# A change to a kernel

A Trainium2 kernel in raw Bass. Each change is traced through the code before it is run; then its result is given, and at the end why.

## The inputs

From the reference program:

~~~python
kernel_name = 'mk_seq_preln_d2_jaxref_r8_cf7c97'
~~~

The reference program's inputs, by name, type and shape:

~~~text
L0_attn_hidden_states: float32 [1, 1024, 512]
L0_attn_in_proj_w: float32 [10304, 512]
L0_attn_conv_weight: float32 [6144, 4]
L0_attn_conv_bias: float32 [6144]
L0_attn_dt_bias: float32 [64]
L0_attn_A_log: float32 [64]
L0_attn_D: float32 [64]
L0_attn_norm_weight: float32 [4096]
L0_attn_out_proj_w: float32 [512, 4096]
L0_ffn_gate_qweight: int32 [64, 1376]
L0_ffn_gate_scales: float32 [4, 1376]
L0_ffn_gate_qzeros: int32 [4, 172]
L0_ffn_gate_g_idx: int32 [512]
L0_ffn_up_qweight: int32 [64, 1376]
L0_ffn_up_scales: float32 [4, 1376]
L0_ffn_up_qzeros: int32 [4, 172]
L0_ffn_up_g_idx: int32 [512]
L0_ffn_down_qweight: int32 [172, 512]
L0_ffn_down_scales: float32 [10, 512]
L0_ffn_down_qzeros: int32 [10, 64]
L0_ffn_down_g_idx: int32 [1376]
L1_attn_Wq: float32 [512, 16, 32]
L1_attn_bq: float32 [16, 32]
L1_attn_Wk: float32 [512, 16, 8]
L1_attn_bk: float32 [16, 8]
L1_attn_Wv: float32 [512, 16, 8]
L1_attn_bv: float32 [16, 8]
L1_ffn_W_base: float32 [512, 512]
L1_ffn_b_base: float32 [512]
L1_ffn_W_router: float32 [8, 512]
L1_ffn_A: float32 [8, 16, 512]
L1_ffn_B: float32 [8, 512, 16]
~~~

## The kernel

This version passes the check below. Parts that the changes do not touch are left out, as marked.

~~~python
from contextlib import ExitStack
import math
import numpy as np
import concourse.bass as bass
from concourse import mybir
F32 = mybir.dt.float32
F32R = mybir.dt.float32r
BF16 = mybir.dt.bfloat16
I32 = mybir.dt.int32
U32 = mybir.dt.uint32
ALU = mybir.AluOpType
ACT = mybir.ActivationFunctionType
AX = mybir.AxisListType
P = 128
L = 1024
D = 512
KT = D // P
HALF = L // 2
NC = L // P
CH = NC // 2
H = 64
HD = 64
G = 8
HG = H // G
GW = HG * HD
NS = 128
TAPS = 4
TILES = GW // P + 2
TB, TC = TILES - 2, TILES - 1
WT = TILES + KT + GW // P
RAW = 4
# ... lines 32 to 40 left out
GU = D // GRP
GD = INTER // GRP
NI = NT * P
# ... lines 44 to 46 left out
NGI = 2 * D // P
NGD = NI // P
# ... lines 49 to 51 left out
def wait(eng, sem, count):
    if isinstance(count, int) and count <= 0:
        return
    eng.wait_ge(sem, count)
# ... lines 56 to 64 left out
        last = pe.matmul(out, lhs(k)[1], rhs(k)[0], start=False, stop=(k == k_tiles - 1))
    return last
def mixer(nc, io, ctx, up, x_res, ident, xn_hi, xn_lo, mean_var2, rstd2, q_prep):
# ... lines 68 to 74 left out
    w_raw = sb("w_raw", [P, RAW, 512])
# ... lines 76 to 81 left out
    norm_w = sb("norm_scale", [P, G, GW // P])
    halo = sb("halo", [P, TILES, TAPS - 1])
# ... lines 84 to 108 left out
    d_g = sb("d_g", [P, GW // P])
    tri = sb("tri_mask", [P, P])
    d_b = sb("d_cols", [P, G * (GW // P)])
# ... lines 112 to 118 left out
    g_rstd = sb("g_rstd", [P, 2])
    xnt = em[:, :, 0:D]
    gate = (gate_first, gate_second)
    w_dt = e_cum
# ... lines 123 to 129 stand in the diff
    s_ident, s_const = sem("s_ident"), sem("s_const")
    s_raw = [sem(f"s_raw{i}") for i in range(RAW)]
    s_graw = sem("s_graw")
    s_dl = [sem("s_dl0"), sem("s_dl1")]
# ... lines 134 to 141 left out
    s_xt, s_gb, s_d, s_prj, s_gate, s_ss, s_out, s_inter, s_intra, s_stn = (
        sem(f"pe_{k}") for k in ("xt", "gb", "d", "prj", "gate", "ss", "out", "inter", "intra", "stn"))
    s_xs, s_e, s_ec, s_cin, s_xc, s_sg, s_zhi, s_sq, s_whi = (
        sem(f"act_{k}") for k in ("xs", "e", "ec", "cin", "xc", "sg", "zhi", "sq", "whi"))
    s_head = sem("ve_head")
    s_gm, s_m, s_tap, s_zlo, s_res, s_t, s_y, s_z, s_stu, s_v, s_wloo = (
        sem(f"ve_{k}") for k in ("gm", "m", "tap", "zlo", "res", "t", "y", "z", "stu", "v", "wloo"))
    s_xdt, s_xw, s_xd, s_std, s_txd, s_rs, s_wlo, s_sum = (
        sem(f"pool_{k}") for k in ("xdt", "xw", "xd", "std", "txd", "rs", "wlo", "sum"))
    MADE_IN = [(0, 1), (2, 3), (4,), (5,)]
    TAPPED = [TAPS, 2 * (TAPS - 1)]
    def tapped(g, hf, j):
        return (g * 2 + hf) * TILES * TAPPED[0] + (g * TILES + hf * j) * (TAPPED[1] - TAPPED[0]) + j * TAPPED[0]
    def hi_of(w):
        return wc_hi[:, w, :] if w < TILES else wr_hi[:, w - TILES, :]
    def lo_of(w):
        return wc_lo[:, w, :] if w < TILES else wr_lo[:, w - TILES, :]
    def k_part(a, k):
        return a[:, k * P:(k + 1) * P]
    ROWS_IN = {4: (0, 1), 5: (2, 3), 6: (4,), 7: (5,)}
    p_row = [p_tile, p_d1, p_tile, p_d1, p_tile, p_tile, p_d1, p_y]
    def rows_in(last, c):
# ... lines 164 to 178 stand in the diff
        if w < 0:
            g, w = g - 1, w + WT
        if w in VE_LO:
# ... lines 182 to 188 stand in the diff
        return w_raw[:, w % RAW, :]
    def raw_ready(eng, g, w):
        if is_zero(g) and TILES <= w < TILES + KT:
            eng.wait_ge(s_graw, 16 * KT)
        else:
            loads = g * len(range(w % RAW, WT, RAW)) + w // RAW + (1 if is_zero(g) and w < TILES else 0)
            eng.wait_ge(s_raw[w % RAW], 16 * loads)
    def half_cols(hf):
        return slice(hf * HALF, (hf + 1) * HALF)
    def conv_tiles(g, last, c):
        def made(c):
            if last and c >= CH:
                return []
            half = 2 * g + c // CH + 1
            return [(half * TILES + j, g + c // CH, j, 1 - c // CH) for j in MADE_IN[c % CH]]
        return (made(c - 1)[1:] if c % CH else []), made(c)[:1], made(c)[1:]
# ... lines 205 to 234 left out
    def sync(sp):
# ... lines 236 to 243 left out
        sp.dma_start(norm_w[:], io["norm_w"]).then_inc(s_const, 16)
# ... lines 245 to 250 left out
        def load_w(g, w):
# ... lines 252 to 255 left out
            split, count = lo_count(g, before)
            wait(sp, split, at(sp, count))
            sp.dma_start(w_raw[:, w % RAW, :], w_rows[bass.ds(row, P), :]).then_inc(s_raw[w % RAW], 16)
# ... lines 259 to 309 left out
            sp.dma_start(q_prep["gi_gu"], q_index_f[:, 0:NGI]).then_inc(s_q_out, 16)
            sp.dma_start(q_prep["gi_d"], q_index_f[:, NGI:]).then_inc(s_q_out, 16)
        def tables():
            sp.wait_ge(s_q_out, 16 * (2 * PART + 4))
# ... lines 314 to 320 stand in the diff
            for w in range(TILES + KT, WT):
                load_w(g, w)
        out_weights(0)
        group(0, False)
# ... lines 325 to 329 left out
    def gpsimd(pool):
        def small_operands():
# ... lines 332 to 334 left out
            pool.tensor_tensor(q_rest, q_raw, q_parts[0], ALU.subtract).then_inc(s_q_op, 1)
# ... lines 336 to 338 left out
            pool.tensor_tensor(q_rest, q_rest, q_parts[1], ALU.subtract).then_inc(s_q_op, 1)
            pool.wait_ge(s_q_op, 4)
            pool.tensor_copy(q_parts[2], q_rest).then_inc(s_q_op, 1)
        def group(g, last):
            for c in range(NC):
# ... lines 344 to 356 left out
                if c < NC - 1:
                    wait(pool, s_stn, st)
                    pool.tensor_tensor(by_head(x_w[:]), by_head(xs[:]), heads(DTW, c), ALU.mult)\
                        .then_inc(s_xw, 1)
                wait(pool, s_intra, n)
                pool.tensor_tensor(by_head(x_dt[:]), by_head(xs[:]), heads(DT, c), ALU.mult)\
                    .then_inc(s_xdt, 1)
                wait(pool, s_y, n)
                pool.tensor_tensor(by_tile(x_d[:]), xbc[:, 0:GW // P, c * P:(c + 1) * P], by_col(d_g[:]), ALU.mult)\
                    .then_inc(s_xd, 1)
                splits = () if last else SPLIT_IN.get(c, ())
                for w in splits:
                    if w in POOL_LO:
# ... lines 370 to 383 stand in the diff
                    up.zeros(pool)
        def sum_squares(m):
            pool.wait_ge(s_sq, m + 1)
            pool.tensor_tensor(squares[:, 0:2 * P], squares[:, 0:2 * P], squares[:, 2 * P:4 * P], ALU.add)\
# ... lines 388 to 393 left out
        def norm(m, slot):
            pool.wait_ge(s_v, m + 1)
            pool.tensor_tensor(g_rstd[:, slot:slot + 1], ssv[:, slot:slot + 1], m_half[:], ALU.pow).then_inc(s_rs, 1)
        def w_rest(g, w):
# ... lines 398 to 419 stand in the diff
    def scalar(act):
        def w_round(g, w):
            raw_ready(act, g, w)
            if w < TILES + KT:
                act.activation(hi_of(w), raw_of(g, w), ACT.Copy).then_inc(s_whi, 1)
            else:
                k = w - TILES - KT
                act.activation(hi_of(w), w_raw[:, w % RAW, :], ACT.Copy, scale=norm_w[:, bass.ds(g, 1), k])\
                    .then_inc(s_whi, 1)
        def tile_in(T, g, j, bank=None):
            p = bank_of(j) if bank is None else bank
            act.wait_ge(s_prj, T + 1)
            wait(act, s_xc, T - 1)
            act.activation(conv[:, j % 2, :], p[:], ACT.Identity, bias=conv_w[:, bass.ds(g, 1), j, TAPS],
                           scale=conv_w[:, bass.ds(g, 1), j, TAPS - 1]).then_inc(s_cin, 1)
        def tile_silu(T, g, j, hf):
            act.wait_ge(s_tap, tapped(g, hf, j) + TAPPED[hf])
            act.activation(xbc[:, j, half_cols(hf)], conv[:, j % 2, :], ACT.Silu).then_inc(s_xc, 1)
        def z_round(m, p):
            act.wait_ge(s_z, m + 1)
            wait(act, s_out, m)
            act.activation(zt_hi[:].rearrange("p k t -> p (k t)"), p[:], ACT.Copy).then_inc(s_zhi, 1)
# ... lines 442 to 445 left out
        def gate_silu(T, j, hf, p=p_gate):
            act.wait_ge(s_gate, T + 1)
            act.activation(gate[hf][:, j, :], p[:], ACT.Silu).then_inc(s_sg, 1)
# ... lines 449 to 464 stand in the diff
                    act.activation(em[:, c % 2, k * 512:(k + 1) * 512], p[:], ACT.Exp).then_inc(s_e, 1)
                if c > 0:
# ... lines 467 to 505 stand in the diff
        act.activation(t_e, t_v, ACT.Abs).then_inc(dt_ac, 1)
        act.wait_ge(dt_ac, 1)
        act.activation(t_e, t_e, ACT.Exp, scale=-1.0).then_inc(dt_ac, 1)
# ... lines 509 to 512 left out
        act.activation(t_rem, t_r, ACT.Exp, scale=-1.0).then_inc(dt_ac, 1)
        tile_in(0, 0, 0, p_tile)
        tile_in(1, 0, 1, p_d1)
        gate_silu(0, 0, 0)
        gate_silu(1, 1, 0, p_in)
        act.wait_ge(dt_tp, 3)
        act.activation(by_half(dtw_t), transposed(p_gb), ACT.Exp).then_inc(dt_ac, 1)
        act.activation(by_half(etot_t), transposed(p_d0), ACT.Exp).then_inc(dt_ac, 1)
        for j in range(TILES):
            tile_silu(j, 0, j, 0)
            if j == 0:
                gate_silu(2, 2, 0, p_x)
            if j + 2 < TILES:
                tile_in(j + 2, 0, j + 2, (p_tile, p_d1)[j % 2])
        gate_silu(3, 3, 0)
        group(0, False)
# ... lines 529 to 535 stand in the diff
    def vector(ve):
        def tile_taps(T, g, j, hf, steps, bank=None):
            p = bank_of(j) if bank is None else bank
            s = j % 2
            base = tapped(g, hf, j)
            for k in steps:
                if k == 0:
                    ve.wait_ge(s_cin, T + 1)
                wait(ve, s_tap, base + k)
                if k < TAPS - 1:
                    tap = TAPS - 2 - k
                    sh = TAPS - 1 - tap
                    ve.scalar_tensor_tensor(out=conv[:, s, sh:], in0=p[:, 0:HALF - sh],
                                            scalar=conv_w[:, bass.ds(g, 1), j, tap],
                                            in1=conv[:, s, sh:], op0=ALU.mult, op1=ALU.add).then_inc(s_tap, 1)
                elif hf == 0:
                    ve.tensor_copy(halo[:, j, :], p[:, HALF - TAPS + 1:]).then_inc(s_tap, 1)
                else:
                    tap = k - TAPS + 1
                    sh = TAPS - 1 - tap
# ... lines 556 to 562 stand in the diff
                .then_inc(s_v, 1)
        def z_rest(m, p):
# ... lines 565 to 571 stand in the diff
            ve.scalar_tensor_tensor(out=x_res[:, c, :], in0=p[:], scalar=g_rstd[:, c % 2:c % 2 + 1],
                                    in1=x_res[:, c, :], op0=ALU.mult, op1=ALU.add).then_inc(s_res, 1)
        def w_rest(g, w):
            ve.wait_ge(s_whi, hi_count(g, w))
            raw, hi, lo = w_raw[:, w % RAW, :], hi_of(w).bitcast(F32), lo_of(w)
            if w < TILES + KT:
                ve.tensor_tensor(lo, raw, hi, ALU.subtract).then_inc(s_wloo, 1)
            else:
                ve.scalar_tensor_tensor(out=lo, in0=raw, scalar=norm_w[:, bass.ds(g, 1), w - TILES - KT],
                                        in1=hi, op0=ALU.mult, op1=ALU.subtract).then_inc(s_wloo, 1)
        def row_stats(k):
            ve.wait_ge(s_res, (G - 1) * NC + k + 1)
            ve.bn_stats(stats[:, k, :], x_res[:, k, :]).then_inc(l2_st, 1)
            ve.wait_ge(l2_st, k + 1)
            ve.bn_aggr(mean_var2[:, k, :], stats[:, k, :]).then_inc(l2_var, 1)
            ve.wait_ge(l2_var, 2 * k + 1)
            ve.tensor_scalar(rstd2[:, k:k + 1], mean_var2[:, k, 1:2], EPS, None, ALU.add).then_inc(l2_var, 1)
        def row_norm(k):
            ve.wait_ge(l2_rs, k + 1)
            wait(ve, l2_tr, k - 1)
            ve.tensor_scalar(up.rows[:, k % 2, :], x_res[:, k, :], mean_var2[:, k, 0:1], rstd2[:, k:k + 1],
                             ALU.subtract, ALU.mult).then_inc(l2_xn, 1)
        def row_rest(k):
            ve.wait_ge(l2_hi, k + 1)
            ve.tensor_tensor(xn_lo[:, :, k * P:(k + 1) * P], p_row[k][:].rearrange("p (k t) -> p k t", k=KT),
                             xn_hi[:, :, k * P:(k + 1) * P].bitcast(F32), ALU.subtract).then_inc(l2_lo, 1)
# ... lines 598 to 606 left out
        def group_index():
            index = ((slice(0, NGI), GU), (slice(NGI, NGI + NGD), GD))
# ... lines 609 to 614 left out
            for cols, groups in index:
                ve.tensor_scalar(q_index_f[:, cols], q_index_f[:, cols], 0.0, float(groups - 1), ALU.max, ALU.min)\
                    .then_inc(s_q_i, 1)
        def group(g, last):
            wait(ve, s_xd, g * NC)
            for k, a in enumerate((dt_t, dtw_t, etot_t)):
                ve.tensor_scalar(head_g[:, k, :, :], a[:, :, bass.ds(g * HG, HG)], 1.0, None, ALU.mult)\
                    .then_inc(s_head, 1)
            ve.tensor_scalar(d_g[:], d_b[:, bass.ds(g * (GW // P), GW // P)], 1.0, None, ALU.mult).then_inc(s_head, 1)
            for c in range(NC):
# ... lines 625 to 638 stand in the diff
                for k in range(2):
                    ve.wait_ge(s_e, 2 * n + k + 1)
                    m = em[:, c % 2, k * 512:(k + 1) * 512].rearrange("p (h t) -> p h t", h=HG // 2)
                    ve.tensor_tensor(m, m, gm.unsqueeze(1).broadcast_to([P, HG // 2, P]), ALU.mult)\
# ... lines 643 to 650 stand in the diff
                    wait(ve, s_z, n)
                    ve.tensor_tensor(y[:], p_in[:], e_cum[:], ALU.mult).then_inc(s_t, 1)
                if c < NC - 1:
                    ve.wait_ge(s_stn, st + 1)
                    wait(ve, s_stu, st)
                    if c > 0:
                        ve.wait_ge(s_std, g * (NC - 2) + c)
                        ve.tensor_tensor(state[:], p_x[:], state_dec[:], ALU.add).then_inc(s_stu, 1)
# ... lines 659 to 672 stand in the diff
                    ve.wait_ge(s_txd, st)
                    ve.tensor_tensor(y[:], y[:], p[:], ALU.add).then_inc(s_y, 1)
                else:
                    ve.wait_ge(s_xd, n + 1)
                    wait(ve, s_sq, n)
                    wait(ve, s_z, n)
                    ve.tensor_tensor(y[:], x_d[:], p[:], ALU.add).then_inc(s_y, 1)
                ve.wait_ge(s_y, n + 1)
# ... lines 681 to 705 stand in the diff
                             xn_hi[:, :, c * P:(c + 1) * P].bitcast(F32), ALU.subtract).then_inc(ln_lo, 1)
        for c in range(NC + 3):
            if c < NC:
                ve.wait_ge(s_x[c], 16)
                ve.bn_stats(stats[:, c, :], x_res[:, c, :]).then_inc(ln_st, 1)
            if 2 <= c < NC + 2:
                ve.wait_ge(ln_rs, c)
                wait(ve, ln_tr, c - 3)
                ve.tensor_scalar(xnt[:, c % 2, :], x_res[:, c - 2, :], mean_var[:, c - 2, 0:1],
                                 rstd[:, c - 2:c - 1], ALU.subtract, ALU.mult).then_inc(ln_xn, 1)
# ... lines 716 to 725 left out
            if c == CH + 1:
                ve.tensor_copy(hi_of(WT - 1), w_dt[:]).then_inc(dt_ve, 1)
# ... lines 728 to 743 left out
        ve.tensor_tensor(t_dt, t_e, t_dt, ALU.subtract).then_inc(dt_ve, 1)
        ve.wait_ge(dt_ve, 8)
        ve.wait_ge(dt_ac, 5)
        ve.tensor_tensor(t_dt, t_dt, t_rem, ALU.mult).then_inc(s_split_dt, 1)
        ve.wait_ge(s_split_dt, 3)
        ve.tensor_tensor(t_dt, t_dt, t_r, ALU.add).then_inc(dt_ve, 1)
        ve.tensor_scalar(head_c[:, 2:3], head_c[:, 3:4], -1.0, None, ALU.mult).then_inc(dt_ve, 1)
# ... lines 751 to 753 left out
        ve.tensor_scalar(t_a, t_dt, head_c[:, 2:3], LOG_FLOOR, ALU.mult, ALU.max).then_inc(ln_st, 1)
        ve.wait_ge(ln_st, NC + 2)
        ve.wait_ge(s_split_dt, 2)
        ve.tensor_tensor_scan(t_cum, t_mask, t_a, 0.0, ALU.mult, ALU.add).then_inc(ln_st, 1)
        ve.wait_ge(ln_st, NC + 3)
        cum_c = t_cum.rearrange("p (c t) -> p c t", t=P)
        ve.tensor_tensor(t_rem.rearrange("p (c t) -> p c t", t=P), cum_c[:, :, P - 1:P].broadcast_to([P, CH, P]),
                         cum_c, ALU.subtract).then_inc(dt_ve, 1)
        ve.tensor_copy(t_parts[0], t_cum).then_inc(dt_ve, 1)
        ve.wait_ge(dt_ve, 12)
        ve.tensor_tensor(t_r, t_cum, t_parts[0], ALU.subtract).then_inc(ln_st, 1)
# ... lines 765 to 767 left out
        ve.tensor_tensor(t_parts[2], t_r, t_parts[1], ALU.subtract).then_inc(dt_ve, 1)
        tile_taps(0, 0, 0, 0, range(TAPS), p_tile)
        ve.wait_ge(dt_tp, 3)
        ve.tensor_copy(by_half(dt_t), transposed(p_y)).then_inc(dt_ve, 1)
        for j in range(1, TILES):
            tile_taps(j, 0, j, 0, range(TAPS), (p_tile, p_d1)[j % 2])
        ve.wait_ge(dt_ac, 7)
        ve.wait_ge(dt_ve, 15)
        ve.tensor_tensor(dtw_t[:], dtw_t[:], dt_t[:], ALU.mult).then_inc(dt_ve, 1)
        ve.wait_ge(dt_ve, 16)
        group(0, False)
        with ve.Fori(1, G - 1) as g:
# ... lines 780 to 787 stand in the diff
        residual(LAST, NC - 1, p_y)
        row_stats(NC - 1)
# ... lines 790 to 810 stand in the diff
            three_pass(pe, p[:], lambda k: (k_part(hi_of(TILES + j), k), k_part(lo_of(TILES + j), k)),
                       lambda k: (xn_hi[:, k, half_cols(hf)], xn_lo[:, k, half_cols(hf)]), KT).then_inc(s_gate, 1)
# ... lines 813 to 820 stand in the diff
            pe.wait_ge(l2_xn, k + 1)
            pe.wait_ge(s_tap, tapped(G - 1, 1, TILES - 1) + TAPPED[1])
            if p_row[k] is p_d1:
                pe.wait_ge(s_e, 2 * (n + 1))
                if k == NC - 2:
                    up.scaled(pe)
            elif p_row[k] is p_tile:
                wait(pe, l2_lo, {2: 1, 4: 3, 5: 5}.get(k, 0))
            for j in range(KT):
                mm = pe.transpose(k_part(p_row[k][:], j), up.rows[:, k % 2, j * P:(j + 1) * P], ident[:])
            mm.then_inc(l2_tr, 1)
        def out_product(m, p):
            wait(pe, s_res, m)
            pe.wait_ge(s_zhi, m + 1)
            three_pass(pe, p[:], lambda k: (zt_hi[:, k, :], zt_lo[:, k, :]),
                       lambda k: (hi_of(TILES + KT + k), lo_of(TILES + KT + k)), GW // P,
                       lambda: pe.wait_ge(s_zlo, m + 1)).then_inc(s_out, 1)
        def group(g, last):
            for c in range(NC):
                n = g * NC + c
                first = isinstance(g, int) and n == 0
                tail = last and c >= CH
                left, now, later = conv_tiles(g, last, c)
                cs = slice(c * P, (c + 1) * P)
                if c % CH == 0:
                    pe.wait_ge(s_xc, (2 * g + c // CH + 1) * TILES - 2)
                if c > 0:
                    pe.wait_ge(s_stu, g * (NC - 1) + c)
                elif first:
                    pe.wait_ge(s_sg, CH - 1)
# ... lines 851 to 855 left out
                wait(pe, s_m, 2 * n)
                wait(pe, s_v, n - 1)
                if c % CH == 0:
                    pe.wait_ge(s_xc, (2 * g + c // CH + 1) * TILES)
                pe.transpose(p_gb[:, P:2 * P], xbc[:, TB, cs], ident[:])
                pe.matmul(p_gb[:, 0:P], xbc[:, TB, cs], xbc[:, TC, cs], start=True, stop=True).then_inc(s_gb, 1)
                pe.wait_ge(s_dl[c % 2], 32 * (g * (NC // 2) + c // 2 + 1))
                if c > 0:
                    wait(pe, s_t, g * (NC - 1) + c - 1)
                    for j in range(GW // P):
                        pe.matmul(p_in[:, j * P:(j + 1) * P], head_rows[:, j, :], d_lhs[:, c % 2, :],
                                  start=True, stop=True)
                wait(pe, s_e, 2 * n)
# ... lines 869 to 876 stand in the diff
                    mm = pe.matmul(p[:], d_lhs[:, c % 2, :], d_rhs[:, c % 2, k * 512:(k + 1) * 512],
# ... lines 878 to 892 stand in the diff
                    pe.wait_ge(s_stu, g * (NC - 1) + c)
                    pe.wait_ge(s_ec, g * (NC - 1) + c)
                    for j in range(GW // P):
                        mm = pe.matmul(p_in[:, j * P:(j + 1) * P], state[:, j * P:(j + 1) * P], xbc[:, TC, cs],
                                       start=True, stop=True)
                    mm.then_inc(s_inter, 1)
                if c < NC - 1:
                    pe.wait_ge(s_gm, 2 * (n + 1))
# ... lines 901 to 917 stand in the diff
                else:
                    wait(pe, s_zlo, n)
                for h in range(HG):
                    a, j = h % 2 * HD, h // 2
# ... lines 922 to 931 stand in the diff
            pe.wait_ge(ln_xn, c + 1)
            wait(pe, ln_lo, c - 1)
            for k in range(KT):
                mm = pe.transpose((p_x, p_in)[c % 2][:, k * P:(k + 1) * P], xnt[:, c % 2, k * P:(k + 1) * P], ident[:])
            mm.then_inc(ln_tr, 1)
        pe.wait_ge(s_split_dt, 1)
        for a in range(2):
            pe.wait_ge(ln_lo, CH * (a + 1))
            three_pass(pe, (p_d0, p_d1)[a][:],
                       lambda k: (k_part(hi_of(WT - 1), k), k_part(lo_of(WT - 1), k)),
                       lambda k: (xn_hi[:, k, half_cols(a)], xn_lo[:, k, half_cols(a)]), KT).then_inc(dt_mm, 1)
# ... lines 943 to 950 stand in the diff
                rows_c = src[:, b * P:(b + 1) * P] if src is not None \
# ... lines 952 to 972 stand in the diff
        pe.wait_ge(l2_lo, NC - 1)
        up.spread_down(pe)
        pe.wait_ge(l2_lo, NC)
        up.product(pe, 0, 0, 1)
    up.banks = (p_d0, p_tile), (p_d1, p_gate), (p_x, p_gb), (p_in, p_y)
    up.free = ((s_res, LAST + 1), (s_zlo, LAST + 1), (s_m, 2 * (LAST + 1)))
    return sync, gpsimd, scalar, vector, tensor
def swiglu_up(nc, io, ctx, up, at_place, xn_hi, xn_lo, h_hi, h_ring, h_rows, h_put, wd_hi, wd_lo, q_prep, early):
# ... lines 981 to 989 left out
    up.rows = h_lo[:].bitcast(F32)
# ... lines 991 to 1025 left out
    def load_q(sp, t, m):
        row = at(sp, (3 * t + m) * P)
        wait(sp, s_wz, 3 * t + m - 2)
        sp.dma_start(q[:, m, :], q_rows[bass.ds(row, P), :]).then_inc(s_q[m], 16)
    def tables(sp):
        index = {k: q_prep[k].rearrange("p n -> (p n)").unsqueeze(0) for k in ("gi_gu", "gi_d")}
        sp.dma_start(row_of[:], io["row_of"]).then_inc(f_gu, 16)
        sp.dma_start(gi_gu, index["gi_gu"].broadcast_to([PART * GU, 2 * D])).then_inc(f_gu, 16)
# ... lines 1034 to 1040 left out
        sp.dma_start(gi_d0, index["gi_d"][:, 0:L].broadcast_to([PART * GD, L])).then_inc(f_d, 16)
        sp.dma_start(gi_d1, index["gi_d"][:, L:NI].broadcast_to([PART * GD, NI - L])).then_inc(f_d, 16)
        sp.wait_ge(f_zero, 3)
        sp.dma_start(sc_d[0:PART * GD, :], q_prep["sc_d"].rearrange("k p n -> (k p n)")
                     .rearrange("(r n) -> r n", n=D)).then_inc(f_scales_d, 16)
# ... lines 1046 to 1048 left out
    def sync(sp):
# ... lines 1050 to 1057 left out
        for done, count in up.free:
            sp.wait_ge(done, count)
# ... lines 1060 to 1073 left out
    def rest(pool, t, m, slot):
        pool.wait_ge(s_hi, 3 * t + m + 1)
        pool.tensor_tensor(w_lo[:, m, :], wf[:, slot, :], w_hi[:, m, :].bitcast(F32), ALU.subtract).then_inc(s_lo, 1)
# ... lines 1077 to 1097 left out
    def round_w(act, t, m, slot):
        u = 3 * t + m
        act.wait_ge(s_wf, u + 1)
        if m < 2:
            wait(act, (s_g, s_u)[m], 2 * t)
        act.activation(dest(wd_hi, w_hi, t, m), wf[:, slot, :], ACT.Copy).then_inc(s_hi, 1)
# ... lines 1104 to 1133 left out
    def scale(ve, t, m, slot):
        u = 3 * t + m
        ve.wait_ge(s_dq, u + 1)
        ve.wait_ge(s_unp, u + 1)
        if m == 1:
            wait(ve, s_lod, t)
        else:
            wait(ve, s_lo, 2 * t + m // 2)
        ve.tensor_tensor(wf[:, slot, :], q[:, m, :], p_z[slot][:], ALU.subtract).then_inc(s_wz, 1)
        ve.wait_ge(s_wz, u + 1)
        ve.tensor_tensor(wf[:, slot, :], wf[:, slot, :], p_s[slot][:], ALU.mult).then_inc(s_wf, 1)
# ... lines 1145 to 1147 left out
    def one_hot(ve, index, hot, col):
        ve.tensor_scalar(hot, index, row_of[0:hot.shape[0], col:col + 1], None, ALU.is_equal).then_inc(f_hot, 1)
# ... lines 1150 to 1157 left out
    def vector(ve):
        def down_rest(t, slot):
            ve.wait_ge(s_hi, 3 * t + 3)
            ve.tensor_tensor(wd_lo[:, bass.ds(t, 1), :].rearrange("p a n -> p (a n)"), wf[:, slot, :],
                             dest(wd_hi, w_hi, t, 2).bitcast(F32), ALU.subtract).then_inc(s_lod, 1)
        def inner(t, hf):
            ve.wait_ge(s_u, 2 * t + hf + 1)
            ve.wait_ge(s_ga, 2 * t + hf + 1)
            ve.tensor_tensor(g_act[:, hf, :], p_u[hf][:], g_act[:, hf, :], ALU.mult).then_inc(s_h, 1)
# ... lines 1167 to 1176 left out
    def spread(pe, t, m, slot):
        u = 3 * t + m
        wait(pe, s_wf, u - 1)
        if isinstance(u, int) and u == 0:
            pe.wait_ge(f_hot, 1)
            pe.wait_ge(f_scales, 32)
        if m == 2:
            rows_t = bass.ds(t * P, P)
            pe.matmul(p_z[slot][:], hot_d[:, rows_t], zp_d[:], start=True, stop=True)
            pe.matmul(p_s[slot][:], hot_d[:, rows_t], sc_d[:], start=True, stop=True).then_inc(s_dq, 1)
            return
        cols = bass.ds(m * NI + t * P, P)
        words = zp_gu[:, cols]
        for k in range(KT):
            r = slice(m * D + k * P, m * D + (k + 1) * P)
            pe.matmul(p_z[slot][:, k * P:(k + 1) * P], hot_gu[0:GU, r], words, start=True, stop=True)
        for k in range(KT):
            r = slice(m * D + k * P, m * D + (k + 1) * P)
            mm = pe.matmul(p_s[slot][:, k * P:(k + 1) * P], hot_gu[:, r], sc_gu[:, cols], start=True, stop=True)
        mm.then_inc(s_dq, 1)
# ... lines 1197 to 1200 left out
    def product(pe, t, m, hf):
        p, done = ((p_g, s_g), (p_u, s_u))[m]
# ... lines 1203 to 1205 left out
        three_pass(pe, p[hf][:],
                   lambda k: (w_hi[:, m, k * P:(k + 1) * P], w_lo[:, m, k * P:(k + 1) * P]),
                   lambda k: (xn_hi[:, k, half_of(hf)], xn_lo[:, k, half_of(hf)]), KT,
                   (lambda: pe.wait_ge(s_lo, 2 * t + m + 1)) if hf == 0 else None).then_inc(done, 1)
    def tensor(pe):
        def tile(t, odd):
            first = isinstance(t, int) and t == 0
# ... lines 1213 to 1225 left out
    up.tables, up.zeros, up.rest, up.round_w, up.unpack, up.scale = tables, zeros, rest, round_w, unpack, scale
    up.hot_gu = hot_of_gu
    up.scaled = lambda pe: pe.wait_ge(s_wf, 1)
    up.hot_down, up.spread, up.spread_down, up.product = hot_of_down, spread, spread_down, product
# ... lines 1230 to 1242 left out
def token_tiles(nc, io, ctx, x_res, h_hi, h_ring, h_rows, h_put, wd_hi, wd_lo, ident, prod, wkv_raw, w_in):
# ... lines 1244 to 1321 left out
    def pipeline(step, first=0):
# ... lines 1323 to 1328 left out
    def _(sp):
        for hf in range(2):
            sp.wait_ge(h_put[hf], 16 * NT)
        sp.dma_start(bq_raw, io["bq"].broadcast_to([2, DH * HQ])).then_inc(w_in[2], 16)
        sp.dma_start(b_raw[:, QW:QKV], io["bkv"].broadcast_to([2, 2 * KVW])).then_inc(w_in[2], 16)
        sp.dma_start(expert[:], io["expert"].broadcast_to([P, E])).then_inc(w_in[2], 16)
        sp.dma_start(b_raw[:, QKV:], io["b_base"].broadcast_to([2, D])).then_inc(w_in[2], 16)
# ... lines 1336 to 1343 left out
        def step(i):
            if 0 < i < NC - 1:
                load_h(i + 1)
            if live(i - 3):
                sp.wait_ge(v_fin, i - 2)
                sp.dma_start(io["out"][bass.ds((i - 3) * P, P), :], out_t[:]).then_inc(s_store, 16)
# ... lines 1350 to 1352 left out
    def _(pool):
        pool.memset(m_half[:], -0.5).then_inc(c_pool, 1)
        pool.memset(zero[:], 0.0).then_inc(c_pool, 1)
        def w_rest(n):
            hi, lo, raw = weights()[n]
            pool.wait_ge(w_hi_s, n + 1)
            pool.tensor_tensor(lo, raw, hi.bitcast(F32), ALU.subtract).then_inc(w_lo_s, 1)
        w_rest(0)
        w_rest(1)
        def step(i):
# ... lines 1363 to 1374 left out
            if i < NC:
# ... lines 1376 to 1379 left out
                pool.tensor_tensor(shift2[:, 0:1], mv2[:, 0:1], rs2[:, 1:2], ALU.mult).then_inc(g_rs2, 1)
                pool.wait_ge(g_rs2, 3 * i + 2)
                pool.tensor_tensor(shift2[:, 1:2], zero[:], shift2[:, 0:1], ALU.subtract).then_inc(g_rs2, 1)
# ... lines 1383 to 1392 left out
    def _(act):
        for n, (hi, lo, raw) in enumerate(weights()):
# ... lines 1395 to 1441 left out
    def _(ve):
# ... lines 1443 to 1454 left out
        ve.scalar_tensor_tensor(out=b_two[:], in0=b_two[:].bitcast(F32), scalar=ident[0:2, 0:1], in1=b_rest,
                                op0=ALU.mult, op1=ALU.add).then_inc(w_bias, 1)
# ... lines 1457 to 1539 left out
        hi, lo, raw = weights()[-1]
# ... lines 1541 to 1545 left out
    def _(pe):
# ... lines 1547 to 1618 left out
def program(nc, io):
    with ExitStack() as outer:
# ... lines 1621 to 1626 left out
        q_prep = {k: nc.dram_tensor(f"q_{k}", shape, dt, kind="Internal").ap() for k, shape, dt in (
            ("sc_gu", [PART, P, NSC], BF16), ("sc_d", [PART, P, NSD], BF16), ("zp_gu", [P, NSC], BF16),
            ("zp_d", [P, NSD], BF16), ("gi_gu", [P, NGI], F32), ("gi_d", [P, NGD], F32))}
        with ExitStack() as held:
# ... lines 1631 to 1633 left out
            with ExitStack() as ctx:
# ... lines 1635 to 1642 left out
                up = Stage()
                mix = mixer(nc, io, ctx, up, x_res, ident, xn_hi, xn_lo, mean_var, rstd, q_prep)
                later = [up_end]
# ... lines 1646 to 1661 left out
                def _(sp):
# ... lines 1663 to 1665 left out
                def _(pool):
# ... lines 1667 to 1669 left out
                def _(act):
# ... lines 1671 to 1673 left out
                def _(ve):
# ... lines 1675 to 1677 left out
                def _(pe):
# ... lines 1679 to 1682 left out
def layouts(v):
# ... lines 1684 to 1735 left out
    index = [np.concatenate([f["L0_ffn_gate_g_idx"], f["L0_ffn_up_g_idx"]]), pad(f["L0_ffn_down_g_idx"], NI, 0)]
# ... lines 1737 to 1766 left out
~~~

## The check

Each version is built for the chip and then run in the instruction-level simulator with its race detector on. The run must end, and the outputs must be finite and agree with the reference within bounds. A version can fail by a data race, a semaphore race, a deadlock, NaN or inf, wrong values, a read of memory that it has not written, or a refusal by the build. The simulator fills memory that was never written with NaN and refuses most reads of bytes that still belong to an earlier tile.

## Change 1, to the kernel above

~~~diff
--- before.py
+++ after.py
@@ -123,7 +123,6 @@
     p_tile, p_gate, p_d0, p_d1 = pb("p_tile"), pb("p_gate"), pb("p_d0"), pb("p_d1")
     p_x, p_in, p_y, p_gb = pb("p_x"), pb("p_in"), pb("p_y"), pb("p_gb")
     gm = p_gb[:, 2 * P:3 * P]
-    ss = p_gb[:, 3 * P:3 * P + 1]
     parts = nc.dram_tensor("cum_parts", [G, PART, HG, L], BF16, kind="Internal").ap()
     w_rows = io["w"].rearrange("n p c -> (n p) c")
     s_x = [sem(f"s_x{i}") for i in range(NC)]
@@ -164,15 +163,19 @@
         return ROWS_IN.get(c, ()) if last else ()
     def y_bank(last, c):
         return p_x if last and c == NC - 1 else p_y
-    def out_bank(last, c):
-        return p_y if last and c == NC - 1 else p_d0
+    def ss_bank(last, c):
+        return p_gate[:, 0:1] if last and CH <= c < NC else p_gb[:, 3 * P:3 * P + 1]
+    def gate_bank(c):
+        return p_tile if c % CH < 2 else p_gate
     def bank_of(j):
-        return (p_tile, p_d1)[j in (1, 3)]
+        return (p_tile, p_gate)[j in (1, 3)]
     SPLIT_IN = {1: (0, 1), 2: (2, 3), 3: (4,), 4: (5, 6), 5: (7,), 6: (8,), 7: (9,)}
     LAST = NC * G - 1
-    VE_LO = list(range(TILES + KT, WT))
-    POOL_LO = list(range(TILES + KT))
-    FIRST = [0, 1, 2, 3, 6, 7, 8, 9, 4, 5]
+    OUT = TILES + KT
+    VE_LO = [OUT, OUT + 1]
+    POOL_LO = list(range(OUT)) + ["scaled", OUT + 2, "scaled", OUT + 3]
+    FIRST = [0, 1, 2, 3, 6, 7, 8, 9, 4, 5] + POOL_LO[OUT:]
+    ROUNDED = [OUT + 2, OUT + 3, OUT, OUT + 1]
     def is_zero(g):
         return isinstance(g, int) and g == 0
     def lo_count(g, w):
@@ -182,7 +185,9 @@
             return s_wloo, g * len(VE_LO) + VE_LO.index(w) + 1
         return s_wlo, g * len(POOL_LO) + (FIRST if is_zero(g) else POOL_LO).index(w) + 1
     def hi_count(g, w):
-        return g * WT + (FIRST.index(w) if is_zero(g) and w in FIRST else w) + 1
+        if w >= OUT:
+            return g * WT + OUT + ROUNDED.index(w) + 1
+        return g * WT + (FIRST.index(w) if is_zero(g) else w) + 1
     def raw_of(g, w):
         if is_zero(g) and TILES <= w < TILES + KT:
             return gate_second[:, w - TILES, :]
@@ -314,7 +319,7 @@
             sp.wait_ge(s_prj, 2 * G * TILES)
             sp.wait_ge(s_xc, 2 * G * TILES)
             sp.wait_ge(s_z, (G - 1) * NC + CH)
-            for w in (WT - 1, TILES - 1):
+            for w in (VE_LO[-1], WT - 1):
                 sp.wait_ge(*lo_count(G - 1, w))
             up.tables(sp)
         def out_weights(g):
@@ -370,14 +375,16 @@
                         w_rest(g + 1, w)
                 if last and c == CH - 1:
                     small_operands()
-                tail = last and c >= CH
-                if not (isinstance(g, int) and n == 0) and not tail:
+                if c == 0:
+                    for w in (OUT + 2, OUT + 3):
+                        out_rest(g, w)
+                if last and c >= CH:
                     norm(n - 1, (c - 1) % 2)
                 if c > 0:
                     pool.wait_ge(s_t, st)
                     pool.wait_ge(s_xd, n + 1)
                     pool.tensor_tensor(y[:], y[:], x_d[:], ALU.add).then_inc(s_txd, 1)
-                if tail:
+                if not (isinstance(g, int) and n == 0) and not (last and c >= CH):
                     norm(n - 1, (c - 1) % 2)
                 if last and c == CH + 1:
                     pool.wait_ge(s_z, (G - 1) * NC + CH)
@@ -398,22 +405,30 @@
             pool.wait_ge(s_whi, hi_count(g, w))
             pool.tensor_tensor(lo_of(w), raw_of(g, w), hi_of(w).bitcast(F32), ALU.subtract)\
                 .then_inc(s_wlo, 1)
+        def out_rest(g, w):
+            raw = w_raw[:, w % RAW, :]
+            scale = norm_w[:, bass.ds(g, 1), w - OUT].broadcast_to([P, D])
+            pool.wait_ge(s_whi, hi_count(g, w))
+            pool.tensor_tensor(raw, raw, scale, ALU.mult).then_inc(s_wlo, 1)
+            done, count = lo_count(g, w)
+            pool.wait_ge(done, count - 1)
+            pool.tensor_tensor(lo_of(w), raw, hi_of(w).bitcast(F32), ALU.subtract).then_inc(s_wlo, 1)
         pool.memset(ones[:], 1.0)
         pool.memset(m_half[:], -0.5).then_inc(ln_rs, 1)
         pool.wait_ge(ln_rs, 1)
         for c in range(NC):
             pool.wait_ge(ln_var, 2 * (c + 1))
             pool.tensor_tensor(rstd[:, c:c + 1], rstd[:, c:c + 1], m_half[:], ALU.pow).then_inc(ln_rs, 1)
-        for w in FIRST:
+        for w in FIRST[:OUT]:
             w_rest(0, w)
         pool.wait_ge(s_parts, 16 * PART * 2)
         group(0, False)
         with pool.Fori(1, G - 1) as g:
             group(g, False)
         group(G - 1, True)
-        up.rest(pool, 0, 0, 0)
         rstd_of(NC - 2)
         sum_squares(LAST)
+        up.rest(pool, 0, 0, 0)
         norm(LAST, (NC - 1) % 2)
         up.rest(pool, 0, 1, 1)
         rstd_of(NC - 1)
@@ -449,16 +464,11 @@
         def group(g, last):
             for c in range(NC):
                 n = g * NC + c
-                first = isinstance(g, int) and n == 0
                 left, now, later = conv_tiles(g, last, c)
                 splits = () if last else SPLIT_IN.get(c, ())
-                for tile in left:
-                    tile_silu(*tile)
                 act.wait_ge(s_xt, n + 1)
                 wait(act, s_xdt, n)
                 act.activation(xs[:], p_x[:], ACT.Copy).then_inc(s_xs, 1)
-                if not first:
-                    z_round(n - 1, p_y)
                 act.wait_ge(s_d, n + 1)
                 wait(act, s_intra, n - 1)
                 for k, p in enumerate((p_d0, p_d1)):
@@ -467,39 +477,37 @@
                     act.activation(e_cum[:], p_in[:], ACT.Exp).then_inc(s_ec, 1)
                 for k in rows_in(last, c):
                     row_round(k)
-                if last and c == NC - 1:
-                    up.round_w(act, 0, 0, 0)
                 for T, tg, j, _ in now:
                     tile_in(T, tg, j)
                 for w in splits:
                     w_round(g + 1, w)
                 if c % CH == 0:
                     wait(act, s_xd, n)
-                for tile in now:
+                for tile in left + now:
                     tile_silu(*tile)
+                if c == 0:
+                    wait(act, s_out, n)
+                    w_round(g, ROUNDED[0])
+                    w_round(g, ROUNDED[1])
                 for T, tg, j, _ in later:
                     tile_in(T, tg, j)
                 if c == 0:
-                    wait(act, s_out, n)
-                    w_round(g, TILES + KT)
-                    w_round(g, TILES + KT + 1)
+                    w_round(g, ROUNDED[2])
+                    w_round(g, ROUNDED[3])
                 act.wait_ge(s_y, n + 1)
                 wait(act, s_ss, n)
                 act.activation(squares[:], y[:], ACT.Square).then_inc(s_sq, 1)
+                z_round(n, y_bank(last, c))
                 made = gate_tile(g, last, c)
                 if made:
-                    wait(act, s_z, n)
-                    gate_silu(CH + n, made[1], made[2])
-                if c == 0:
-                    w_round(g, TILES + KT + 2)
-                    w_round(g, TILES + KT + 3)
+                    gate_silu(CH + n, made[1], made[2], gate_bank(c))
         for c in range(NC):
             act.wait_ge(ln_tr, c + 1)
             act.activation(xn_hi[:, :, c * P:(c + 1) * P], (p_x, p_in)[c % 2][:].rearrange("p (k t) -> p k t", k=KT),
                            ACT.Copy).then_inc(ln_hi, 1)
             if c >= CH:
                 w_round(0, c - CH)
-        for w in FIRST[CH:]:
+        for w in FIRST[CH:OUT]:
             w_round(0, w)
         act.wait_ge(s_const, 16 * 6)
         act.wait_ge(dt_ve, 4)
@@ -529,7 +537,7 @@
         with act.Fori(1, G - 1) as g:
             group(g, False)
         group(G - 1, True)
-        z_round(LAST, y_bank(True, NC - 1))
+        up.round_w(act, 0, 0, 0)
         row_round(NC - 2)
         up.round_w(act, 0, 1, 1)
         row_round(NC - 1)
@@ -556,7 +564,7 @@
                     ve.scalar_tensor_tensor(out=conv[:, s, 0:sh], in0=halo[:, j, tap:],
                                             scalar=conv_w[:, bass.ds(g, 1), j, tap],
                                             in1=conv[:, s, 0:sh], op0=ALU.mult, op1=ALU.add).then_inc(s_tap, 1)
-        def variance(m, slot):
+        def variance(m, slot, ss):
             ve.wait_ge(s_ss, m + 1)
             wait(ve, s_rs, m - 1)
             ve.tensor_scalar(ssv[:, slot:slot + 1], ss, 1.0 / GW, EPS, ALU.mult, ALU.add)\
@@ -565,7 +573,7 @@
             ve.wait_ge(s_zhi, m + 1)
             ve.tensor_tensor(zt_lo[:].rearrange("p k t -> p (k t)"), p[:],
                              zt_hi[:].rearrange("p k t -> p (k t)").bitcast(F32), ALU.subtract).then_inc(s_zlo, 1)
-        def residual(m, c, p):
+        def residual(m, c, p=p_d0):
             ve.wait_ge(s_out, m + 1)
             ve.wait_ge(s_rs, m + 1)
             wait(ve, s_res, m)
@@ -625,14 +633,16 @@
                 n = g * NC + c
                 st = g * (NC - 1) + c
                 first = isinstance(g, int) and n == 0
-                _, now, later = conv_tiles(g, last, c)
+                left, now, later = conv_tiles(g, last, c)
                 tail = last and c >= CH
                 ve.wait_ge(s_gb, n + 1)
                 wait(ve, s_m, 2 * n)
                 ve.tensor_tensor(gm, p_gb[:, 0:P], tri[:], ALU.mult).then_inc(s_gm, 1)
                 ve.tensor_copy(b_tok[:], p_gb[:, P:2 * P]).then_inc(s_gm, 1)
-                if not first:
-                    z_rest(n - 1, p_y)
+                for tile in left:
+                    tile_taps(*tile, range(1 if c == 1 else 2, TAPPED[tile[3]]))
+                if tail:
+                    variance(n - 1, (c - 1) % 2, ss_bank(last, c))
                 for k in rows_in(last, c):
                     row_norm(k)
                 ve.wait_ge(s_gm, 2 * (n + 1))
@@ -643,8 +653,9 @@
                         .then_inc(s_m, 1)
                 for tile in now:
                     tile_taps(*tile, range(TAPPED[tile[3]]))
-                if not first and not tail:
-                    variance(n - 1, (c - 1) % 2)
+                if tail:
+                    residual(n - 1, c - 1)
+                    row_stats(c - 1)
                 if c > 0:
                     ve.wait_ge(s_inter, st)
                     wait(ve, s_sq, n)
@@ -659,14 +670,10 @@
                     else:
                         wait(ve, s_inter, st)
                         ve.tensor_copy(state[:], p_x[:]).then_inc(s_stu, 1)
-                if tail:
-                    variance(n - 1, (c - 1) % 2)
-                elif not first:
-                    residual(n - 1, (c - 1) % NC, p_d0)
                 for tile in later:
                     tile_taps(*tile, range(1))
-                if last and c == NC - 1:
-                    up.scale(ve, 0, 0, 0)
+                if not first and not tail:
+                    variance(n - 1, (c - 1) % 2, ss_bank(last, c))
                 p = y_bank(last, c)
                 ve.wait_ge(s_intra, n + 1)
                 if c > 0:
@@ -681,25 +688,31 @@
                 ve.wait_ge(s_sg, g * NC + (CH if c < CH else NC))
                 ve.tensor_tensor(by_tile(p[:]), by_tile(y[:]), gate[c // CH][:, :, c % CH * P:(c % CH + 1) * P], ALU.mult)\
                     .then_inc(s_z, 1)
-                if tail:
-                    residual(n - 1, c - 1, out_bank(last, c))
+                if not first and not tail:
+                    residual(n - 1, (c - 1) % NC)
                 for k in rows_in(last, c):
                     row_rest(k)
+                if last and c == NC - 1:
+                    up.scale(ve, 0, 0, 0)
+                z_rest(n, p)
                 if last and c == 2:
                     zero_bits()
                 if last and c == CH - 1:
                     group_index()
-                if last and c > 0:
+                if last and 0 < c < CH:
                     row_stats(c - 1)
                 if last and c == NC - 2:
                     up.hot_gu(ve)
                     up.unpack(ve, 0, 0)
                     up.unpack(ve, 0, 1)
-                for tile in later:
-                    tile_taps(*tile, range(1, TAPPED[tile[3]]))
                 if c == 0:
-                    for k in range(GW // P):
-                        w_rest(g, TILES + KT + k)
+                    for w in VE_LO:
+                        w_rest(g, w)
+                elif c == CH and later:
+                    tile_taps(*later[0], range(1, TAPPED[later[0][3]]))
+                else:
+                    for tile in later:
+                        tile_taps(*tile, range(1, 2))
         def ln_rest(c):
             ve.wait_ge(ln_hi, c + 1)
             ve.tensor_tensor(xn_lo[:, :, c * P:(c + 1) * P], (p_x, p_in)[c % 2][:].rearrange("p (k t) -> p k t", k=KT),
@@ -780,8 +793,7 @@
             group(g, False)
         group(G - 1, True)
         row_norm(NC - 2)
-        z_rest(LAST, y_bank(True, NC - 1))
-        variance(LAST, (NC - 1) % 2)
+        variance(LAST, (NC - 1) % 2, ss_bank(True, NC))
         up.scale(ve, 0, 1, 1)
         row_rest(NC - 2)
         up.hot_down(ve)
@@ -790,21 +802,20 @@
         row_norm(NC - 1)
         row_rest(NC - 1)
     def tensor(pe):
-        def conv_tile(T, g, j, hf, bank=None):
-            if bank is None:
-                if bank_of(j) is p_tile:
-                    wait(pe, s_tap, tapped(g, hf, {2: 1, 4: 3}.get(j, j)))
+        def conv_tile(T, g, j, hf, bank=None, made=0):
+            if bank is not None:
+                wait(pe, s_tap, TAPS * (j - 1))
+            elif j in (1, 2, 4):
+                wait(pe, s_sg, made)
             else:
-                wait(pe, s_tap, TAPS * (j - 1))
+                wait(pe, s_tap, tapped(g, hf, {3: 2}.get(j, j)))
             if hf == 0:
                 pe.wait_ge(s_whi, hi_count(g, j))
                 pe.wait_ge(*lo_count(g, j))
             three_pass(pe, (bank_of(j) if bank is None else bank)[:],
                        lambda k: (k_part(hi_of(j), k), k_part(lo_of(j), k)),
                        lambda k: (xn_hi[:, k, half_cols(hf)], xn_lo[:, k, half_cols(hf)]), KT).then_inc(s_prj, 1)
-        def gate_product(T, g, j, hf, p=p_gate):
-            if p is p_gate:
-                wait(pe, s_sg, 1 if isinstance(T, int) and T == CH - 1 else T)
+        def gate_product(g, j, hf, p=p_gate):
             if hf == 0:
                 pe.wait_ge(s_whi, hi_count(g, TILES + j))
                 pe.wait_ge(*lo_count(g, TILES + j))
@@ -813,8 +824,15 @@
         def next_gate(g, last, n, c):
             tile = gate_tile(g, last, c)
             if tile:
-                gate_product(CH + n, *tile)
-        def sum_rows(m):
+                tg, j, hf = tile
+                if c % CH < 2:
+                    pe.wait_ge(s_tap, tapped(tg, hf, 2 * j) + TAPPED[hf])
+                elif c % CH == 2:
+                    pe.wait_ge(s_tap, tapped(tg, hf, 4))
+                else:
+                    pe.wait_ge(s_sg, CH + n)
+                gate_product(*tile, gate_bank(c))
+        def sum_rows(m, ss):
             pe.wait_ge(s_sum, 2 * (m + 1))
             pe.matmul(ss, squares[:, 0:P], ones[:], start=True, stop=True).then_inc(s_ss, 1)
         def row_transpose(k, n):
@@ -869,8 +887,6 @@
                 wait(pe, s_res, n - 1)
                 if first:
                     pe.wait_ge(s_tap, TILES * TAPS)
-                for _, tg, j, hf in left:
-                    pe.wait_ge(s_tap, tapped(tg, hf, j) + TAPPED[hf])
                 for k in rows_in(last, c - 1):
                     pe.wait_ge(l2_lo, k + 1)
                 for k, p in enumerate((p_d0, p_d1)):
@@ -878,15 +894,18 @@
                                    start=True, stop=True)
                 mm.then_inc(s_d, 1)
                 for tile in now:
-                    conv_tile(*tile)
+                    conv_tile(*tile, made=CH + n)
                 if c == 1:
                     pe.wait_ge(s_whi, (g + 1) * WT)
-                    pe.wait_ge(*lo_count(g, WT - 1))
-                if not first and not tail:
+                    for w in (VE_LO[-1], WT - 1):
+                        pe.wait_ge(*lo_count(g, w))
+                if tail:
+                    pe.wait_ge(s_sg, LAST + 1)
+                    wait(pe, s_v, n - 1)
+                    sum_rows(n - 1, ss_bank(last, c))
+                if not first:
                     pe.wait_ge(s_e, 2 * n + 1)
                     out_product(n - 1, p_d0)
-                    pe.wait_ge(s_m, 2 * (n + 1))
-                    sum_rows(n - 1)
                 for k in rows_in(last, c):
                     row_transpose(k, n)
                 if c > 0:
@@ -901,17 +920,11 @@
                     pe.wait_ge(s_xw, g * (NC - 1) + c + 1)
                     pe.wait_ge(s_xs, n + 1)
                     pe.matmul(p_x[:], b_tok[:], x_w[:], start=True, stop=True).then_inc(s_stn, 1)
-                if last and c == NC - 1:
-                    pe.wait_ge(s_e, 2 * (n + 1))
-                    pe.wait_ge(s_res, n - 1)
-                    up.spread(pe, 0, 0, 0)
-                if later:
-                    pe.wait_ge(s_e, 2 * (n + 1))
                 for tile in later:
-                    conv_tile(*tile)
+                    conv_tile(*tile, made=CH + n)
                 pe.wait_ge(s_m, 2 * (n + 1))
-                if tail:
-                    sum_rows(n - 1)
+                if not first and not tail:
+                    sum_rows(n - 1, ss_bank(last, c))
                 pe.wait_ge(s_xdt, n + 1)
                 if last and c == NC - 1:
                     pe.wait_ge(s_xs, n + 1)
@@ -922,10 +935,6 @@
                     mm = pe.matmul(y_bank(last, c)[a:a + HD, j * P:(j + 1) * P], x_dt[:, h * HD:(h + 1) * HD],
                                    em[:, c % 2, h * P:(h + 1) * P], start=True, stop=True)
                 mm.then_inc(s_intra, 1)
-                if tail:
-                    if c < NC - 1:
-                        pe.wait_ge(s_e, 2 * (n + 1))
-                    out_product(n - 1, out_bank(last, c))
                 next_gate(g, last, n, c)
         pe.wait_ge(s_ident, 16)
         for c in range(NC):
@@ -943,8 +952,8 @@
         conv_tile(0, 0, 0, 0, p_tile)
         pe.wait_ge(dt_ve, 4)
         conv_tile(1, 0, 1, 0, p_d1)
-        gate_product(0, 0, 0, 0)
-        gate_product(1, 0, 1, 0, p_in)
+        gate_product(0, 0, 0)
+        gate_product(0, 1, 0, p_in)
         pe.wait_ge(dt_ve, 11)
         for src, dst in ((t_dt, p_y), (t_rem, p_gb), (None, p_d0)):
             for b in range(CH):
@@ -952,21 +961,24 @@
                     else t_cum[:, (b + 1) * P - 1:(b + 1) * P].broadcast_to([P, P])
                 mm = pe.transpose(dst[:, b * P:(b + 1) * P], rows_c, ident[:])
             mm.then_inc(dt_tp, 1)
-        gate_product(2, 0, 2, 0, p_x)
+        gate_product(0, 2, 0, p_x)
         for j in range(2, TILES):
             conv_tile(j, 0, j, 0, (p_tile, p_d1)[j % 2])
-        gate_product(3, 0, 3, 0)
+        pe.wait_ge(s_sg, 1)
+        gate_product(0, 3, 0)
         pe.wait_ge(dt_ve, 15)
         group(0, False)
         with pe.Fori(1, G - 1) as g:
             group(g, False)
         group(G - 1, True)
-        pe.wait_ge(s_sg, LAST + 1)
+        pe.wait_ge(s_res, LAST)
+        up.spread(pe, 0, 0, 0)
+        pe.wait_ge(s_v, LAST)
         pe.wait_ge(l2_lo, NC - 2)
         up.spread(pe, 0, 1, 1)
+        sum_rows(LAST, ss_bank(True, NC))
+        out_product(LAST, p_y)
         row_transpose(NC - 2, LAST)
-        sum_rows(LAST)
-        out_product(LAST, p_y)
         up.product(pe, 0, 0, 0)
         up.product(pe, 0, 1, 0)
         row_transpose(NC - 1, LAST)
~~~

### Trace

1. Hunks in order.
 - Setup: `ss` is replaced by `ss_bank` (p_gb column 3P, or p_gate column 0 in the tail). `out_bank` is dropped. `bank_of` 1 and 3 move from p_d1 to p_gate. `gate_bank` gives p_tile or p_gate.
 - Weights: VE_LO shrinks to OUT, OUT+1. POOL_LO gains "scaled" entries. ROUNDED = [OUT+2, OUT+3, OUT, OUT+1].
 - Pool: `out_rest` scales w_raw in place, and `norm` moves.
 - ScalarE: `z_round(n)` now runs in its own chunk, and `tile_silu` moves.
 - VectorE: taps, `variance`, `residual` and `z_rest` move.
 - TensorE: `conv_tile` gets `made`, `next_gate` gets new waits, and `sum_rows`, `out_product` and the epilogue move.

2. Constants. GW = 512, TILES = 6, KT = 4, OUT = 10, WT = 14, CH = 4, NC = 8. POOL_LO has 10 + 4 = 14 entries. `POOL_LO.index(12)` is 11 and index(13) is 13, as "scaled" precedes each. FIRST has the same tail. `lo_count(g,12)` = 14g+12, and `count - 1` = 14g+11 is the increment of the scaling multiply. The order on Pool is ten rests, then scaled, 12, scaled, 13: for group 0 the ten in the prologue, then c==0. For group 1 the ten rests run in group 0's chunks, but `splits` are taken before c==0's out_rest. `SPLIT_IN` has no key 0, so group 0's out_rest in chunk 0 comes before the group 1 splits. The counts agree.

3. hi_count. ScalarE rounds ROUNDED[0..3] in chunk 0, giving 14g+11..14. `w_round` for `w >= OUT` goes in the order 12, 13, 10, 11, as hi_count says. RAW slots are 12→0, 13→1, 10→2, 11→3. `raw_ready` counts loads by slot, not by order. The sync loads run in order 10..13, each waiting on `lo_count(g, before)`, with `before` set in lines left out; from group 1 on slot 0's previous tenant is 8, and slot 2's is 6. Nothing loops on the new round order.

4. Is the scaled raw clobbering a reader? `out_rest` writes w_raw slots 0 and 1 after `s_whi` reaches hi_count, so the ScalarE read is done. Next group's load of slot 0 (w=0) waits on lo_count of its predecessor 12, which is on s_wlo and final. Slots 2, 3 wait on s_wloo. This closes as far as `before` names that predecessor; that line is left out. The operand is SBUF, `broadcast_to([P, D])` from [P,1], D = 512 = GW: legal.

5. Numerics: hi = Copy(raw·scale) rounded, lo = raw·scale − hi. VectorE used to fuse this; the same value.

6. Conv banks, c = 0 of group g. MADE_IN[0] = (0,1); for g=0, `made(0)` gives half 1, T = 6, 7, g 0, hf 1. Conv 0 into p_tile waits `s_tap >= tapped(g,1,0)`, all the taps before it, so p_tile's previous user must be done. That user may be the gate product of the previous c%CH==1 chunk: conv then chunk 2's tile 2 must wait its silu. For j in (1,2,4) the wait is `s_sg >= made`, made = CH+n.

7. Gates. Gate at chunk c is numbered CH+n and its silu makes s_sg CH+n+1. conv j=1 at c=0 into p_gate: the last gate in p_gate is from chunk n−1 (number CH+n−1), done at s_sg = CH+n. This matches. j=2 at c=1 `later` or `left`: MADE_IN[1] = (2,3). At c=1 conv_tiles gives left = made(0)[1:] = tile 1, now = tile 2, later = tile 3. So j=2 at c=1 uses p_tile; gate at c=0 in p_tile, number CH+n−1, is done at s_sg = CH+n. It matches. j=4 at c=2: p_tile held the gate of c=1; same form, and it matches. j=3 at c=1 `later` in p_gate waits `tapped(…,2)`, all taps of tile 1 done. j=5 at c=3 in p_tile waits tapped(…,5), all of tile 4. j=0 waits on all of the previous half; p_tile's last user there is tile 5. These close.

8. Gate products. c%CH==0: gate into p_tile waits `tapped(tg,hf,0)+TAPPED`. `tg,hf` come from left-out gate_tile, which must name the conv half being made at c; the deciding line is absent. Tile 0 is finished in `now` with all taps. At c%CH==1: tile 2, fully tapped in `now`. At c==2 the wait is `tapped(…,4)`, i.e. tile 3 fully tapped; tile 3's p_gate is free. At c==3: s_sg >= CH+n, the previous gate in p_gate. These close.

9. Tap order on VectorE. At c=0 `now` = tile 0 in full, `later` = tile 1 with `range(1)`. After z_rest: c==0 takes only w_rest, so tile 1's remainder runs at c=1 as `left` from range(1): matched. c=1: later tile 3 does step 0, then the else branch does step 1; c=2 left does `range(2, …)`: matched. c=3: MADE_IN[3] = (5,), no later. c=4 (==CH): tile 1 step 0, then `tile_taps(later[0], range(1, full))`. At c=5, left = tile 1 gets `range(2, TAPPED)` again, since `c == 1` is false.

10. Does that repeat occur? At c=5, `left = made(4)[1:]` is tile 1 of half 2g+2, with hf = 1 − 1 = 0 and TAPPED[0] = 4. The printed lines run steps 1, 2, 3 at the end of c=4 and then 2, 3 a second time at c=5: six increments of s_tap where `tapped` allots four. `later` is empty at c == CH only for the last group, so this happens in groups 0 to 6, first in chunk 5 of group 0.

11. Consequence in group 0. Take base = tapped(1,0,1). After c=4, s_tap is base+4. At c=5 ScalarE's `tile_silu` waits `s_tap >= base + 4`, which is already met. VectorE's repeated step 2 writes `conv[:, 1, sh:]` after only `wait(ve, s_tap, base + 2)`; its completion makes base+5. Is there another order between the two? ScalarE reaches the silu through s_xt, s_d, s_prj and its weight waits, none of which follow the repeated step. VectorE reaches it through s_gb, with no wait on s_xc. So the silu read of conv slot 1 and the repeated write are unordered.

12. Further effects. The repeated step 2 adds the tap 0 term twice. s_tap is two ahead afterwards, so tile 2's `wait(ve, s_tap, base + k)` is satisfied before its own predecessor completes. The Trainium skill's Vector engine page warns that a same-engine read-after-write without a semaphore can read stale data, so the chained taps on conv also lose their order. PE's waits on `tapped` (tile 3 into p_gate) pass before the repeat has read p_gate, a bank conflict between PE and VectorE.

13. Other moved places, briefly. `z_rest(n)` now follows ScalarE's z_round in the same chunk, by `s_zhi >= n+1`; z_round waits `s_out >= n`, which PE's out_product(n−1) gives earlier in chunk n, before intra. No cycle. `residual` reads p_d0 after s_out and s_rs; PE's next d waits `s_res, n - 1`. Tail `ss` uses p_gate column 0 after `s_sg >= LAST+1` and `s_v >= n−1`; the gate silus are over there. These close.

14. Weighing. The doubled steps are fixed by Python loops and occur on every schedule. They meet an unordered access on conv at group 0, chunk 5, before any output exists for comparison. Wrong values would also follow, from the tap added twice, but the detector speaks first. A deadlock is not expected, since an overshooting s_tap only loosens waits. The forecast is a data race.

Verdict before the run: it fails with a data race (chance of passing: 5 in 100).

### Result

The version failed with a data race.

~~~text
RaceCondition: Single-core race (core 0)
WRITE(halo) without proper synchronization with prior op WRITE(halo) which is DVE instruction #189, but this WRITE is only synchronized with DVE instructions through #188.
Prior Instruction I-3053 : DVE TensorCopy wait:S[ve_tap]>=67 out=[dt.float32@halo_set+3:[[18, 128], [1, 3]]] in=[dt.float32@p_gate_set+509:[[512, 128], [1, 3]]]  update:S[ve_tap]++1
Current Instruction I-3061 : DVE TensorCopy wait:S[ve_tap]>=67 out=[dt.float32@halo_set+3:[[18, 128], [1, 3]]] in=[dt.float32@p_gate_set+509:[[512, 128], [1, 3]]]  update:S[ve_tap]++1
~~~

## Trying a fix

Steps 9 and 10 found it. Base `tapped(1, 0, 1)` is 64, so both DVE copies waiting for `ve_tap` 67 are step 3 of tile 1. I-3061, in chunk 5, repeats I-3053's write of `halo`. Chunk `CH + 1` must skip `left`, because chunk `CH` finishes it.

~~~diff
--- before.py
+++ after.py
@@ -640,5 +640,5 @@
                 ve.tensor_tensor(gm, p_gb[:, 0:P], tri[:], ALU.mult).then_inc(s_gm, 1)
                 ve.tensor_copy(b_tok[:], p_gb[:, P:2 * P]).then_inc(s_gm, 1)
-                for tile in left:
+                for tile in left if c != CH + 1 else ():
                     tile_taps(*tile, range(1 if c == 1 else 2, TAPPED[tile[3]]))
                 if tail:
~~~

Each tile now issues its six or four steps once: tile 1 of half 0 entirely in chunk 4, tile 3 split over chunks 5 and 6. The counts that ScalarE and TensorE wait for match `tapped` again, and no wait is added, so no new cycle arises. The remaining risk is a second fault hidden until now, most likely in the reuse of `w_raw` slots, whose load waits are partly left out, or in the tail's moved bank uses. Chance of passing: 86 in 100.

The patched version passed the check.

The run confirms that skipping `left` in chunk `CH + 1` is enough for this check; the patched version was not run on a chip. The patch cures the fault: the repeated steps are gone, no wait is added, and no overlap or part of the change is given up. The forecast's risk over `w_raw` rests partly on left-out load lines, as it says, and the run showed no such fault.

## Why change 1 failed

A wait for a count does not by itself order an instruction after an increment that comes after those that fill that count. Steps 0, 1 and 2 of the tile fill base + 3, so when step 3 is issued twice, the second copy's wait leaves out the first copy's own increment. The message shows that rule: the second write is synchronized only up to the instruction before the first copy.

Before the change, all steps of a `later` tile after step 0 stood in one loop at the end of the same chunk, and VectorE had no `left` loop, so each step was issued once.

The halo pair copies the same source, but step 2 also adds tap 0 twice and `s_tap` runs two ahead, so later tap chains lose their waits. The Trainium skill's Vector engine page reports stale same-engine reads on trn2 without a semaphore; harm on a chip is likely (not run).

The trace in hindsight. The forecast was right. Steps 9 and 10 decided it, and their counts hold. Steps 11 and 14 put the first clash on conv, "an unordered access on conv", between the ScalarE silu and the repeated write; the message instead names two VectorE writes of `halo`. The conv and p_gate clashes of steps 11 and 12 are likely but not run, and the patched version, without the repeat, has neither. Step 6 says "chunk 2's tile 2"; `MADE_IN` puts tile 2 in chunk 1 and tile 4 in chunk 2. Its guess that the gate product of a `c % CH == 1` chunk may be the last user of p_tile before conv 0 is also false: that user is tile 5, as step 7 says, except in chunk 0 of group 0, where it is tile 4 of the prologue (tile 5 goes to p_d1 there); the wait covers both. Steps 4 and 8 rest on left-out lines (`before`, `gate_tile`), as they say.

To carry over. When a change splits a tile's steps between the end of one chunk and the start of the next, list the step numbers each chunk issues for every tile and check that their total matches the count that the semaphore formula allots.
